# A change to a kernel

A Trainium2 kernel in raw Bass. Each change is traced through the code before it is run; then its result is given, and at the end why.

## The inputs

The reference program's inputs, by name, type and shape:

~~~text
x: float32 [16, 128, 256]
ctx_512: float32 [16, 128, 64]
L0_xattn_Wq: float32 [256, 256]
L0_xattn_Wkv_expand: float32 [512, 64]
L0_xattn_Wout: float32 [256, 256]
L0_ffn_gate_w: float32 [256, 32]
L0_ffn_w_gate: float32 [32, 256, 96]
L0_ffn_w_up: float32 [32, 256, 96]
L0_ffn_w_down: float32 [32, 96, 256]
~~~

## The kernel

This version passes the check below. Parts that the changes do not touch are left out, as marked.

~~~python
import itertools
from contextlib import ExitStack
import concourse.bass as bass
from concourse import mybir
F32 = mybir.dt.float32
BF16 = mybir.dt.bfloat16
I32 = mybir.dt.int32
ALU = mybir.AluOpType
ACT = mybir.ActivationFunctionType
ET = mybir.EngineType
AX_X = mybir.AxisListType.X
P = 128
NB, D = 16, 256
NH, HD = 16, 16
SEG, DIL = 64, 2
GR = SEG // DIL
NG = P // GR
PAIRS = D // 32
LAT = 64
NE, INTER, TOPK = 32, 96, 8
CAP = 2 * (NB * P * TOPK // NE)
XW = D + 2 * NE
QT = CAP // P
STRIDE = (QT + 1) * P
MAXB = NB * P * TOPK // P + NE
UN = 8
AHEAD = 3
TAB = MAXB + 2 * UN
LEAD = UN - 2
IDLE = 2 * UN + 2
XG_ROWS = NE * STRIDE + IDLE * P
Y_ROWS = NB * P * TOPK
YW = TOPK * D
YB = 10
LAST = (4, 4, 4, 2, 2)
GU = 2 * 2 * INTER
WX = GU + D
FAR = 65536.0
EPS = 1e-5
LOW = -87.3
FIRST_CONST = 4
B_CONST = FIRST_CONST + 23
N_CONST = 49
assert MAXB % UN == 0
class Steps:
    def __init__(self, sem, names):
        self.sem, self.names = sem, names.split()
    def at(self, tile, name):
        return len(self.names) * tile + self.names.index(name) + 1
def there(tile):
    return not isinstance(tile, int) or tile >= 0
ROOT = "veps"
def first_token(g):
    return SEG * (g // DIL) + g % DIL
def build(nc, x, ctx_in, wq, wkv, wout, gate_w, w_gate, w_up, w_down, out):
    stack = ExitStack()
    with stack:
        def sb(name, shape, dt=F32):
            return stack.enter_context(nc.sbuf_tensor(name, shape, dt))
        def sem(name):
            return stack.enter_context(nc.semaphore(name))
        xg = nc.dram_tensor("queues", (XG_ROWS, XW), F32).ap()
        yr = nc.dram_tensor("results", (Y_ROWS, D), F32).ap()
        bank = [stack.enter_context(nc.psum_tensor(f"bank{i}", [P, 512], F32)) for i in range(8)]
# ... lines 65 to 80 left out
        before = sb("before", [P, P], BF16)
# ... lines 82 to 160 left out
        xtT = sb("xtT", [P, 2, 2, P])
        th = sb("th", [P, 2, INTER])
        tg = sb("tg", [P, 2, INTER])
        hg = sb("hg", [P, 2, INTER])
        hT = sb("hT", [INTER, 2, P])
        wcol = sb("wcol", [P, UN, 2], I32)
        ys = sb("ys", [P, UN, D])
# ... lines 168 to 196 left out
        peH = Steps(sem("peH"), "count place table")
        dveH = Steps(sem("dveH"), "took nblk nblkb skipb cum past tp n n2 fe fx tg tw tx")
        peF = {n: sem(f"peF_{n}") for n in ("xT", "gu", "hT", "y")}
        actF = {n: sem(f"actF_{n}") for n in ("xT", "th", "y")}
        dveF = {n: sem(f"dveF_{n}") for n in ("w", "tg", "hg", "hT")}
        drained = sem("drained")
        paired = sem("paired")
# ... lines 204 to 222 left out
        def three_stages(eng, step, tables):
            def at(k, par):
                if isinstance(k, int):
                    step(*(t if 0 <= t < NB else None for t in (k, k - 1, k - 2)), par)
                else:
                    step(k, k - 1, k - 2, par)
# ... lines 229 to 237 left out
        def neighbours(engine, entries, most):
            return nc.values_load_multi_w_load_instructions(
                entries, engines=(engine,), min_val=0, max_val=most,
                skip_runtime_bounds_check_because="the tables hold rows and columns of these arrays only")[1]
        def pad_queues(eng, engine, first, last):
            for e0 in range(first, last, 8):
                rows = neighbours(engine, tab_p[0:1, e0:e0 + 8], NE * STRIDE - P)
                for r in rows:
                    eng.dma_start(xg[bass.ds(r, P), :], zeros[:, :]).then_inc(pad_zero, 16)
        def store(eng, b, first, last):
            for g in range(first, last):
                t0 = first_token(g)
                eng.dma_start(out[b, t0:t0 + DIL * (GR - 1) + 1:DIL, :],
                              fin[GR * g:GR * (g + 1), b % 4, :]).then_inc(stored[b % 4], 16)
        def combined(k):
            return wall[:, k * YW:(k + 1) * YW]
        @block.sync
        def _(sp):
            def load_x(g, b0, b1, s):
                t0 = first_token(g)
                sp.dma_start(xs[GR * g:GR * (g + 1), b0:b1, :],
                             x[b0:b1, t0:t0 + DIL * (GR - 1) + 1:DIL, :].rearrange("b i d -> i b d")
                             ).then_inc(s, 16)
# ... lines 261 to 286 left out
            def load_block(t, s, row):
                sp.dma_start(xt[:, s, :], xg[bass.ds(row, P), :]).then_inc(xt_in[s], 16)
            def rows_of(first):
                return neighbours(ET.SP, tab_x[0:1, bass.ds(first, UN)], XG_ROWS - P)
            for t, row in zip((0, 1), rows_of(0)[LEAD:]):
                load_block(t, t, row)
            for t, row in zip(range(2, UN + 2), rows_of(UN)):
                if t >= UN:
                    sp.wait_ge(peF["xT"], t - UN + 1)
                    sp.wait_ge(dveF["w"], t - UN + 1)
                load_block(t, t % UN, row)
            with sp.Fori(0, rounds) as j:
                rows = rows_of(j * UN + 2 * UN)
                for u in range(UN):
                    t = j * UN + u
                    turned = sp.snap(t + 3)
                    sp.wait_ge(peF["xT"], turned)
                    sp.wait_ge(dveF["w"], turned)
                    load_block(t, (u + 2) % UN, rows[u])
            sp.wait_ge(drained, 1)
            def load_results(b):
                r = b * P * TOPK
                sp.dma_start(combined(b % YB), yr[r:r + P * TOPK, :].rearrange("(p k) d -> p (k d)", k=TOPK)
                             ).then_inc(y_in[b % YB], 16)
# ... lines 311 to 321 left out
        def _(pool):
            n = 0
            def put(op, *args, **kw):
                nonlocal n
                if n:
                    pool.wait_ge(consts, n)
                op(*args, **kw).then_inc(consts, 1)
                n += 1
            def mask_x(a, par):
                if isinstance(a, int) and a in (0, 2):
                    pool.wait_ge(x_in[a // 2], 16 * NG)
                    pool.wait_ge(ctx_loaded[a // 2], 16)
                if there(a - 2):
                    pool.wait_ge(peA.sem, peA.at(a - 2, "o"))
                pool.tensor_tensor(gm[:, par, :], xs[:, bass.ds(a, 1), :].rearrange("p a d -> p (a d)"),
                                   own[:, :], ALU.mult).then_inc(poolA.sem, 1)
                pool.tensor_copy(ct[:, par, 0:LAT], cs[:, bass.ds(a, 1), :].rearrange("p a d -> p (a d)")
                                 ).then_inc(poolA.sem, 1)
# ... lines 340 to 367 left out
            def late_constants():
                put(pool.memset, zeros[:, 0:D + NE], 0.0)
                put(pool.memset, zeros[:, D + NE:XW].bitcast(I32), int(FAR))
                put(pool.memset, onesb[:, :], 1.0)
                put(pool.memset, ones32[:, :], 1.0)
# ... lines 373 to 393 left out
            def root_r(k):
                pool.wait_ge(dveN.sem, dveN.at(k, "vr"))
                pool.tensor_tensor(rz[:, 1:2], ve[:, 1:2], power[:, 1:2], ALU.pow
                                   ).then_inc(poolN.sem, 2 if isinstance(k, int) and k >= NB else 1)
            def root_a(k):
                pool.wait_ge(dveN.sem, dveN.at(k, "va"))
                pool.tensor_tensor(rz[:, 0:1], ve[:, 0:1], power[:, 0:1], ALU.pow
                                   ).then_inc(poolN.sem, 2 if isinstance(k, int) and k < 2 else 1)
            def step(a, b, r, par):
                if isinstance(a, int) and a == 0:
                    mask_x(1, 1)
                    root_a(0)
                    late_constants()
                    pool.wait_ge(consts, n)
                if a is not None and not (isinstance(a, int) and a >= NB - 2):
                    mask_x(a + 2, par)
                if isinstance(a, int) and a == 1:
                    for u in range(UN):
                        pool.indirect_dma_start(
# ... lines 413 to 419 left out
                if r is not None:
# ... lines 421 to 423 left out
                    for k in range(TOPK):
                        if k == 3 and not (isinstance(r, int) and r == NB - 1):
                            root_r(r + 3)
                        if k == 6 and not (isinstance(r, int) and r >= NB - 3):
                            root_a(r + 3)
                        pool.indirect_dma_start(
# ... lines 430 to 435 left out
            def touch():
                pool.tensor_tensor(pscrap[:, :], ident[0:1, 0:1], ident[0:1, 1:2], ALU.add).then_inc(held, 1)
# ... lines 438 to 441 left out
            with pool.Fori(0, rounds) as j:
                for u in range(UN):
                    pool.wait_ge(held, j * UN + (u + 1))
                    pool.wait_ge(actF["y"], j * UN + (u + 3))
                    touch()
                    pool.indirect_dma_start(
# ... lines 448 to 463 left out
        def _(pe):
# ... lines 465 to 480 left out
            def scores(b, g, par):
                m = g // 2
                pe.matmul(pS[g % 2][:, :], identb[:, :],
                          causal[:, :].unsqueeze(1).to_broadcast([P, 4, P]),
                          start=True, stop=False)
                pe.matmul(pS[g % 2][:, :], qS[:, g % 2, m, :], kP[:, par, m, :, :],
                          start=False, stop=True).then_inc((peS if g < 2 else peB).sem, 1)
            def turn_probs(b, g, bank_read):
                exp_done = actB if g else actE
                pe.wait_ge(exp_done.sem, exp_done.at(b, f"e{g}"))
                if bank_read is not None:
                    pe.wait_ge(*bank_read)
                for q in range(4):
                    ins = pe.transpose(pT[g % 2][:, q * P:(q + 1) * P], pr[:, g % 2, q, :], ident[:, :])
                ins.then_inc(peB.sem, 1)
            def values(b, g, par):
                pe.wait_ge(actB.sem, actB.at(b, f"T{g}"))
                m, s = g // 2, g % 2
                for q in range(4):
                    ins = pe.matmul(pO[32 * q:32 * q + 32, m * P:(m + 1) * P],
                                    vX[:, par, 4 * m + q, 2 * s:2 * s + 2, :].rearrange("p a c -> p (a c)"),
                                    prT[:, s, q, :], start=(s == 0), stop=(s == 1),
                                    tile_position=(0, 32 * q))
                ins.then_inc(peB.sem, 1)
            def front(a, par, r=None):
                if there(a - 1):
                    pe.wait_ge(dveA.sem, dveA.at(a - 1, "scale"))
                    pe.wait_ge(actA.sem, actA.at(a - 1, "v"))
# ... lines 509 to 519 left out
            def step(a, b, r, par):
# ... lines 521 to 526 left out
                if b is not None:
                    if there(b - 1):
                        pe.wait_ge(dveY.sem, dveY.at(b - 1, "add"))
                    values(b, 0, pb)
# ... lines 531 to 544 left out
                                           ident[:, :])
                    ins.then_inc(peR.sem, 1)
                if b is not None:
                    scores(b, 3, pb)
                    values(b, 1, pb)
                    turn_probs(b, 2, (actB.sem, actB.at(b, "T0")))
                if r is not None:
                    if a is not None:
                        pe.wait_ge(dveA.sem, dveA.at(a, "scale"))
                    pe.wait_ge(actX.sem, actX.at(r + 2, "r"))
                    for kk in range(2):
                        ins = pe.matmul(pA[:, 0:NE], xT[:, 1, kk, :], gw[:, kk, :],
                                        start=(kk == 0), stop=(kk == 1))
                    ins.then_inc(peR.sem, 1)
                if a is not None:
                    pe.wait_ge(actA.sem, actA.at(a, "cT"))
                    for m in range(2):
                        pe.matmul(pC[:, m * P:(m + 1) * P], wkvT[:, m * P:(m + 1) * P], cT[:, :],
                                  start=True, stop=True)
                    pe.matmul(pC[:, D:2 * D], cT[:, :], wkvT[:, D:2 * D], start=True, stop=True
                              ).then_inc(peA.sem, 1)
                if a is not None:
                    pe.wait_ge(dveN.sem, dveN.at(a, "x1"))
                    for kk in range(2):
                        ins = pe.transpose(pX[:, kk * P:(kk + 1) * P], x1[:, par, kk * P:(kk + 1) * P], ident[:, :])
                    ins.then_inc(peA.sem, 1)
                if b is not None:
                    values(b, 2, pb)
                if a is not None:
                    pe.wait_ge(actX.sem, actX.at(a, "a"))
                if a is not None:
                    for m in range(2):
                        for kk in range(2):
                            ins = pe.matmul(pX[:, m * P:(m + 1) * P], wqT[:, kk, m * P:(m + 1) * P],
                                            xT[:, 0, kk, :], start=(kk == 0), stop=(kk == 1))
                    ins.then_inc(peA.sem, 1)
                if r is not None:
                    pe.wait_ge(dveR.sem, dveR.at(r, "pickb"))
                    pe.matmul(pA[:, NE:2 * NE], before[:, :], pickb[:, :], start=True, stop=False)
                    pe.matmul(pA[:, NE:2 * NE], onesb[:, :], seen[:, :], start=False, stop=True
                              ).then_inc(peR.sem, 1)
                if b is not None:
                    turn_probs(b, 3, (actB.sem, actB.at(b, "T1")))
                if a is not None:
                    pe.wait_ge(dveK, a + 1)
                    pe.wait_ge(actA.sem, actA.at(a, "q"))
                    scores(a, 0, par)
                if a is not None and not (isinstance(a, int) and a == NB - 1):
                    front(a + 1, 1 - par, r)
                if b is not None:
                    values(b, 3, pb)
                if b is not None:
                    pe.wait_ge(dveB.sem, dveB.at(b, "rX"))
                    for m in range(2):
                        ins = pe.transpose(pO[:, D + m * P:D + (m + 1) * P],
                                           rX[:, 8 * m:8 * m + 8, :].rearrange("p h c -> p (h c)"), ident[:, :])
                    ins.then_inc(peB.sem, 1)
                if a is not None:
                    if b is not None:
                        pe.wait_ge(actB.sem, actB.at(b, "e3"))
                    scores(a, 1, par)
                if b is not None:
                    pe.wait_ge(dveB.sem, dveB.at(b, "oT"))
                    for kk in range(2):
                        ins = pe.matmul(pO[:, D:2 * D], oT[:, kk, :], woT[:, kk, :],
                                        start=(kk == 0), stop=(kk == 1))
                    ins.then_inc(peB.sem, 1)
            front(0, 0)
            pe.wait_ge(consts, B_CONST)
            def tables():
                pe.wait_ge(dveR.sem, dveR.at(NB - 1, "seen"))
                pe.wait_ge(actB.sem, actB.at(NB - 1, "T3"))
                pe.matmul(pW[0:NE, NE:NE + 1], seen[:, :], onesb[:, 0:1], start=True, stop=True
                          ).then_inc(peH.sem, 1)
                pe.wait_ge(dveH.sem, dveH.at(0, "skipb"))
                pe.matmul(pW[0:NE, NE + 1:NE + 2], upto[:, :], nblkb[:, :], start=True, stop=True)
                pe.matmul(pW[0:1, 96:96 + NE], took[:, :], ident[0:NE, 0:NE], start=True, stop=True)
                pe.matmul(pW[0:1, 130:131], nblkb[:, :], onesb[0:NE, 0:1], start=True, stop=True
                          ).then_inc(peH.sem, 1)
                pe.wait_ge(dveH.sem, dveH.at(0, "n"))
                pe.matmul(pW[0:1, 140:140 + TAB], onesb[0:NE, 0:1], past[:, :], start=True, stop=True)
                pe.matmul(pW[0:1, 326:326 + TAB], skipb[:, :], past[:, :], start=True, stop=True
                          ).then_inc(peH.sem, 1)
                pe.wait_ge(dveH.sem, dveH.at(0, "tx"))
            three_stages(pe, step, tables)
            pe.wait_ge(experts_loaded, 16 * 3 * (NE // 8))
            rounds = pe.value_load(tab_n[0:1, 0:1], min_val=1, max_val=MAXB // UN)
            def block_T(t, u, j):
                s = u % UN
                pe.wait_ge(xt_in[s], 16 * (j + (u // UN + 1)))
                if there(t - 2):
                    pe.wait_ge(actF["xT"], t - 1)
                for kk in range(2):
                    ins = pe.transpose(bank[u % 2][:, kk * P:(kk + 1) * P],
                                       xt[:, s, kk:D:2], ident[:, :])
                ins.then_inc(peF["xT"], 1)
            def gu(t, u, e):
                pe.wait_ge(actF["xT"], t + 1)
                if there(t - 2):
                    pe.wait_ge(dveF["hg"], t - 1)
                for kk in range(2):
                    ins = pe.matmul(bank[2 + u % 2][:, 0:2 * INTER].rearrange("p (g i) -> p g i", g=2),
                                    xtT[:, u % 2, kk, :],
                                    wall[:, bass.ds(e, GU)].rearrange(
                                        "p (g k i) -> p g k i", g=2, k=2)[:, :, kk, :],
                                    start=(kk == 0), stop=(kk == 1))
                ins.then_inc(peF["gu"], 1)
            def turn_h(t, u):
                pe.wait_ge(dveF["hg"], t + 1)
                pe.transpose(bank[4 + u % 2][0:INTER, 0:P], hg[:, u % 2, :], ident[:, :]
                             ).then_inc(peF["hT"], 1)
            def down(t, u, e):
                pe.wait_ge(dveF["hT"], t + 1)
                pe.wait_ge(actF["y"], t + 1)
                pe.matmul(bank[6 + u % 2][:, 0:D], hT[:, u % 2, :], wall[0:INTER, bass.ds(e, WX)][:, GU:WX],
                          start=True, stop=True).then_inc(peF["y"], 1)
            for t in range(3):
                block_T(t, t, 0)
            last_two = [nc.alloc_register(ET.PE, f"last_two{u}") for u in range(2)]
            carried = [bass.RuntimeValue.of_register_unchecked(r).with_bounds(min_val=0, max_val=(NE - 1) * WX) for r in last_two]
            for t, e in zip((0, 1), neighbours(ET.PE, tab_g[0:1, LEAD:UN], (NE - 1) * WX)):
                pe.reg_mov(last_two[t], e)
                gu(t, t, e)
            turn_h(0, 0)
            with pe.Fori(0, rounds) as j:
                e = neighbours(ET.PE, tab_g[0:1, bass.ds(j * UN + UN, UN)], (NE - 1) * WX)
                for u in range(UN):
                    t = j * UN + u
                    block_T(t + 3, u + 3, j)
                    gu(t + 2, u, e[u])
                    turn_h(t + 1, u + 1)
                    down(t, u, e[u - 2] if u >= 2 else carried[u])
                for u in range(2):
                    pe.reg_mov(last_two[u], e[UN - 2 + u])
            for b in range(NB):
                ps = bank[b % 8]
                if b >= 8:
                    pe.wait_ge(actC, b - 7)
                pe.wait_ge(y_in[b % YB], 16 * (b // YB + 1))
                for n in range(6, TOPK):
                    pe.matmul(ps[:, 0:D], ident[:, :], combined(b % YB)[:, n * D:(n + 1) * D],
                              start=(n == 6), stop=False)
                pe.wait_ge(pooled, b + 1)
                pe.matmul(ps[:, 0:D], ident[:, :], pair_z[:, b % 4, :], start=False, stop=False)
                pe.wait_ge(paired, b + 1)
                for n in range(2):
                    pe.matmul(ps[:, 0:D], ident[:, :], pair_y[:, b % 4, n * D:(n + 1) * D], start=False, stop=False)
                pe.wait_ge(kept, b + 1)
                pe.matmul(ps[:, 0:D], ident[:, :], xs[:, b, :], start=False, stop=True).then_inc(peC, 1)
        @block.scalar
        def _(act):
            act.dma_start(pr[:, 0, :, :].rearrange("p a b -> p (a b)").rearrange("p (m d) -> p m d", m=2),
                          wq.rearrange("(m p) d -> p m d", p=P)).then_inc(small_loaded, 16)
            act.dma_start(pr[:, 1, :, :].rearrange("p a b -> p (a b)").rearrange("p (m d) -> p m d", m=2),
                          wout.rearrange("(m p) d -> p m d", p=P)).then_inc(small_loaded, 16)
            act.dma_start(prT[:, 0, 0:2, :].rearrange("p a b -> p (a b)").rearrange("p (m l) -> p m l", m=4),
                          wkv.rearrange("(m p) l -> p m l", p=P)).then_inc(small_loaded, 16)
            act.dma_start(gw[:, :, :], gate_w.rearrange("(k p) e -> p k e", p=P)).then_inc(small_loaded, 16)
            act.wait_ge(consts, FIRST_CONST)
            act.wait_ge(wt_ps, 1)
            act.copy(wqT[:, :, :].rearrange("p a b -> p (a b)"), bank[4][:, :]).then_inc(wt_sb, 1)
            act.copy(woT[:, :, :].rearrange("p a b -> p (a b)"), bank[5][:, :]).then_inc(wt_sb, 1)
            act.copy(wkvT[0:LAT, :], bank[6][0:LAT, :]).then_inc(wt_sb, 1)
            def exps(b, g):
                max_done = dveB if g else dveM
                act.wait_ge(max_done.sem, max_done.at(b, f"m{g}"))
                for q in range(4):
                    hd = 8 * (g // 2) + 2 * q + g % 2
                    ins = act.activation(pr[:, g % 2, q, :], pS[g % 2][:, q * P:(q + 1) * P], ACT.Exp,
                                         bias=nmax[:, 4 * g + q:4 * g + q + 1], accum_out=den[:, hd:hd + 1])
                ins.then_inc((actB if g else actE).sem, 1)
            def probs_T(b, g):
                act.wait_ge(peB.sem, peB.at(b, f"T{g}"))
                act.copy(prT[:, g % 2, :, :].rearrange("p a b -> p (a b)"), pT[g % 2][:, :]).then_inc(actB.sem, 1)
            def flat2(t):
                return t.rearrange("p a b -> p (a b)")
            def exps_A(a):
                act.wait_ge(dveA.sem, dveA.at(a, "sub"))
                act.activation(flat2(eA[:, :, :]), flat2(sA[:, :, :]), ACT.Exp, scale=float(HD) ** -0.5
                               ).then_inc(actA.sem, 1)
            def turned_context(a):
                act.wait_ge(peA.sem, peA.at(a, "cT"))
                act.copy(cT[:, :], pC[:, 0:P]).then_inc(actA.sem, 1)
            def step(a, b, r, par):
                if b is not None:
                    exps(b, 1)
                    probs_T(b, 0)
                    probs_T(b, 1)
                    exps(b, 2)
                if r is not None:
                    act.wait_ge(peR.sem, peR.at(r, "x2T"))
                    act.copy(xT[:, 1, :, :].rearrange("p a b -> p (a b)"), pX[:, D:2 * D]
                             ).then_inc(actX.sem, 1 if a is not None else 2)
                if isinstance(a, int) and a == 0:
                    act.wait_ge(consts, B_CONST)
                if b is not None:
                    probs_T(b, 2)
                if a is not None:
                    act.wait_ge(peA.sem, peA.at(a, "x1T"))
                    act.copy(xT[:, 0, :, :].rearrange("p a b -> p (a b)"), pX[:, 0:D]
                             ).then_inc(actX.sem, 1 if r is not None else 2)
                if b is not None:
                    exps(b, 3)
                if r is not None:
                    act.wait_ge(dveR.sem, dveR.at(r, "clamp"))
                    act.activation(er[:, :], lc[:, :], ACT.Exp).then_inc(actR.sem, 1)
                if a is not None:
                    act.wait_ge(dveK, a + 1)
                    act.copy(vX[:, par, :, 0:4:3, :],
                             pC[:, D:2 * D].rearrange("p (j s c) -> p j s c", s=2, c=HD)).then_inc(actA.sem, 1)
                    act.wait_ge(peA.sem, peA.at(a, "q"))
                    for s in range(2):
                        ins = act.activation(flat2(qS[:, s, :, :]), pX[:, 0:D], ACT.Copy, scale=qmask[:, s:s + 1])
                    ins.then_inc(actA.sem, 1)
                if b is not None:
                    probs_T(b, 3)
                if a is not None and not (isinstance(a, int) and a == NB - 1):
                    turned_context(a + 1)
                if a is not None:
                    exps(a, 0)
                if b is not None:
                    act.wait_ge(peB.sem, peB.at(b, "rT"))
                    act.copy(flat2(rT[:, :, :]), pO[:, D:2 * D]).then_inc(actB.sem, 1)
                if a is not None and not (isinstance(a, int) and a == NB - 1):
                    exps_A(a + 1)
            turned_context(0)
            exps_A(0)
            three_stages(act, step, lambda: None)
            act.wait_ge(dveH.sem, dveH.at(0, "tp"))
            pad_queues(act, ET.Activation, NE // 2, NE)
            act.wait_ge(dveH.sem, dveH.at(0, "tx"))
            rounds = act.value_load(tab_n[0:1, 0:1], min_val=1, max_val=MAXB // UN)
            def block_T(t, u):
                act.wait_ge(peF["xT"], t + 1)
                if there(t - 2):
                    act.wait_ge(peF["gu"], t - 1)
                act.copy(xtT[:, u % 2, :, :].rearrange("p a b -> p (a b)"), bank[u % 2][:, 0:D]
                         ).then_inc(actF["xT"], 1)
            def tanh(t, u):
                act.wait_ge(peF["gu"], t + 1)
                if there(t - 2):
                    act.wait_ge(dveF["tg"], t - 1)
                act.activation(th[:, u % 2, :], bank[2 + u % 2][:, 0:INTER], ACT.Tanh, scale=0.5
                               ).then_inc(actF["th"], 1)
            def y(t, u):
                act.wait_ge(peF["y"], t + 1)
                act.wait_ge(dveF["w"], t + 1)
                act.activation(ys[:, u, :], bank[6 + u % 2][:, 0:D], ACT.Copy,
                               scale=wcol[:, u, 0:1].bitcast(F32)).then_inc(actF["y"], 1)
            for k in range(2):
                act.copy(spare[0:1, k:k + 1], tab_n[0:1, 0:1]).then_inc(actF["y"], 1)
            for t in range(3):
                block_T(t, t)
            for t in range(2):
                tanh(t, t)
            with act.Fori(0, rounds) as j:
                for u in range(UN):
                    t = j * UN + u
                    block_T(t + 3, u + 3)
                    tanh(t + 2, u)
                    y(t, u)
            b = 0
            for c, n in enumerate(LAST):
                for i in range(n):
                    if b >= 4:
                        act.wait_ge(stored[b % 4], 16 * NG * (b // 4))
                    act.wait_ge(dveC[c].sem, dveC[c].at(0, "r"))
                    act.activation(fin[:, b % 4, :], bank[b % 8][:, 0:D], ACT.Identity,
                                   bias=nb[:, c % 2, i:i + 1], scale=rs[:, c % 2, i:i + 1]).then_inc(actC, 1)
                    b += 1
                    act.wait_ge(actC, b)
                    store(act, b - 1, 0, 2)
        @block.vector
        def _(dve):
            def hold(k=0):
                return dve.memset(scrap[0:1, k:k + 1], 0.0)
            def stats(steps, t, names, i, src):
                dve.bn_stats(st6[:, i, :], src).then_inc(steps.sem, 1)
                dve.wait_ge(steps.sem, steps.at(t, names[0]))
                hold()
                dve.bn_aggr(mv[:, i, :], st6[:, i, :]).then_inc(steps.sem, 1)
            def variance(i0, i1):
                n = slice(i0, i1)
                var = mv[:, n, 1:2].rearrange("p n o -> p (n o)")
                return dve.tensor_scalar(ve[:, n], var, EPS, None, ALU.add)
            def scaled(dst, src, i):
                return dve.tensor_scalar(dst, src, mv[:, i, 0:1], rz[:, i:i + 1], ALU.subtract, ALU.mult)
            def xrow(t):
                return xs[:, bass.ds(t, 1), 0:D].rearrange("p t d -> p (t d)")
            def flat2(t):
                return t[:, :, :].rearrange("p a b -> p (a b)")
            def maxes(b, g):
                scores_done, steps = (peB if g > 1 else peS), (dveB if g else dveM)
                dve.wait_ge(scores_done.sem, scores_done.at(b, f"S{g}"))
                dve.tensor_reduce(nmax[:, 4 * g:4 * g + 4],
                                  pS[g % 2][:, :].rearrange("p (h k) -> p h k", h=4),
                                  AX_X, ALU.max, negate=True).then_inc(steps.sem, 1)
            def shifted_scores(a):
                dve.wait_ge(peA.sem, peA.at(a, "s"))
                scr = pA[:, D:2 * D].rearrange("p (j k) -> p j k", j=PAIRS)
                dve.tensor_reduce(mA[:, :], scr, AX_X, ALU.max).then_inc(dveA.sem, 1)
                dve.wait_ge(dveA.sem, dveA.at(a, "max"))
                dve.tensor_tensor(sA[:, :, :], scr, mA[:, :].unsqueeze(2).to_broadcast([P, PAIRS, GR]),
                                  ALU.subtract).then_inc(dveA.sem, 1)
            def turn_x(a, par):
                dve.wait_ge(poolA.sem, poolA.at(a, "gm"))
                dve.transpose(gT[:, :], gm[:, par, :]).then_inc(dveA.sem, 1)
            def keys(a, par):
                dve.wait_ge(peA.sem, peA.at(a, "kv"))
                for q in range(4):
                    rows = slice(32 * q, 32 * q + 32)
                    ins = dve.tensor_copy(kP[rows, par, :, q, :], pC[rows, 0:D].rearrange("p (m k) -> p m k", m=2))
                ins.then_inc(dveK, 1)
            def step(a, b, r, par):
                if a is not None:
                    A, s = (lambda name: dveA.at(a, name)), dveA.sem
                if b is not None:
                    B, v = (lambda name: dveB.at(b, name)), dveB.sem
                if r is not None:
                    R, t = (lambda name: dveR.at(r, name)), dveR.sem
                if b is not None:
                    maxes(b, 1)
                if a is not None:
                    dve.wait_ge(actA.sem, actA.at(a, "e"))
                    dve.tensor_reduce(dA[:, :], eA[:, :, :], AX_X, ALU.add).then_inc(s, 1)
                    dve.wait_ge(s, A("sum"))
                    dve.reciprocal(rA[:, :], dA[:, :]).then_inc(s, 1)
                    dve.transpose(flat2(eAT), flat2(eA)).then_inc(s, 1)
                if r is not None:
                    dve.wait_ge(peB.sem, peB.at(r, "y"))
                    dve.tensor_tensor(yB[:, :], pO[:, D:2 * D], x1[:, par, :], ALU.add).then_inc(dveY.sem, 1)
                    dve.wait_ge(dveY.sem, dveY.at(r, "add"))
                    stats(dveY, r, ("stats",), 1, yB[:, :])
                    dve.wait_ge(dveY.sem, dveY.at(r, "aggr"))
                    variance(1, 2).then_inc(dveN.sem, 1)
                if b is not None:
                    maxes(b, 2)
                if r is not None:
                    dve.wait_ge(poolN.sem, poolN.at(r + 2, "r"))
                    if there(r - 2):
                        dve.wait_ge(scattered[par], 16 * TOPK // 2 * (r - par))
                        dve.wait_ge(kept, r - 1)
# ... lines 887 to 901 left out
                if a is not None:
                    dve.wait_ge(poolN.sem, poolN.at(a, "a"))
                    scaled(x1[:, par, :], oA[:, :], 0).then_inc(dveN.sem, 1)
                if a is not None and not (isinstance(a, int) and a == NB - 1):
                    turn_x(a + 1, 1 - par)
                if a is not None and r is None:
                    if a == 0:
                        dve.wait_ge(consts, B_CONST)
                    keys(a, par)
                if r is not None:
                    if isinstance(r, int) and r == 0:
                        dve.wait_ge(consts, N_CONST)
                    dve.wait_ge(peR.sem, peR.at(r, "lg"))
                    lg = pA[:, 0:NE]
                    dve.tensor_reduce(top[:, :], lg, AX_X, ALU.max).then_inc(t, 1)
                    dve.wait_ge(t, R("top"))
                    dve.tensor_scalar(lc[:, :], lg, top[:, 0:1], LOW, ALU.subtract, ALU.max).then_inc(t, 1)
                    dve.wait_ge(t, R("clamp"))
                    hold()
                    dve.max(m8[:, :], lc[:, :]).then_inc(t, 1)
                    dve.wait_ge(t, R("m8"))
                    hold()
                    dve.match_replace(lr[:, :], m8[:, :], lc[:, :], 1.0).then_inc(t, 1)
                    dve.wait_ge(t, R("mr"))
                    dve.tensor_scalar(pickb[:, :], lr[:, :], 0.5, None, ALU.is_gt).then_inc(t, 1)
                    if a is not None:
                        keys(a, par)
                    dve.wait_ge(t, R("pickb"))
                    dve.tensor_tensor_scan(x2[:, par, D + NE:XW].bitcast(I32), ones32[:, :], pickb[:, :],
                                           row0[:, bass.ds(r, 1)], ALU.mult, ALU.add).then_inc(t, 1)
                    dve.wait_ge(actR.sem, actR.at(r, "e"))
                    dve.scalar_tensor_tensor(ew[:, :], er[:, :], 1.0, pickb[:, :], ALU.mult, ALU.mult,
                                             accum_out=es[:, :]).then_inc(t, 1)
                    dve.wait_ge(t, R("ew"))
                    dve.reciprocal(ri[:, :], es[:, :]).then_inc(t, 1)
                if r is not None:
                    dve.wait_ge(peR.sem, peR.at(r, "pos"))
                    pos = pA[:, NE:2 * NE]
                    dve.scalar_tensor_tensor(away[:, :], pos, -1.0, ufar[:, :], ALU.mult, ALU.add).then_inc(t, 1)
                    dve.scalar_tensor_tensor(fits[:, :], pos, float(CAP), pickb[:, :], ALU.is_lt, ALU.mult
                                             ).then_inc(t, 1)
                    dve.wait_ge(t, R("fits"))
                    dve.scalar_tensor_tensor(x2[:, par, D:D + NE],
                                             ew[:, :], ri[:, 0:1], fits[:, :], ALU.mult, ALU.mult).then_inc(t, 1)
                    dve.tensor_tensor(seen[:, :], seen[:, :], pickb[:, :], ALU.add).then_inc(t, 1)
                    dve.tensor_tensor(away[:, :], away[:, :], fits[:, :], ALU.mult).then_inc(t, 1)
                    dve.wait_ge(t, R("near8"))
                    hold()
                    dve.max(near[:, :], away[:, :]).then_inc(t, 1)
                if b is not None:
                    dve.wait_ge(actB.sem, actB.at(b, "e3"))
                    dve.reciprocal(rden[:, :], den[:, :]).then_inc(v, 1)
                    dve.wait_ge(v, B("inv"))
                    dve.tensor_copy(rX[:, :, :], rden[:, :].unsqueeze(2).to_broadcast([P, NH, HD])).then_inc(v, 1)
                if a is not None:
                    maxes(a, 0)
                if r is not None:
                    dve.wait_ge(t, R("near"))
                    dve.tensor_scalar(xidx[:, par, :], near[:, :], -1.0, FAR, ALU.mult, ALU.add).then_inc(t, 1)
                if a is not None and not (isinstance(a, int) and a == NB - 1):
                    shifted_scores(a + 1)
                if b is not None:
                    dve.wait_ge(actB.sem, actB.at(b, "rT"))
                    dve.tensor_tensor(flat2(oT), pO[:, 0:D], flat2(rT), ALU.mult).then_inc(v, 1)
            turn_x(0, 0)
            shifted_scores(0)
            def tables():
                H, s = (lambda name: dveH.at(0, name)), dveH.sem
                dve.wait_ge(peH.sem, peH.at(0, "count"))
                dve.tensor_scalar(took[:, :], pW[0:NE, NE:NE + 1], float(CAP), None, ALU.min).then_inc(s, 1)
                dve.wait_ge(s, H("took"))
                dve.tensor_scalar(junk[:, :], thr[:, :], took[:, 0:1], 0.0, ALU.is_lt, ALU.add,
                                  accum_out=nblk[:, :]).then_inc(s, 1)
                dve.wait_ge(s, H("nblk"))
                dve.tensor_copy(nblkb[:, :], nblk[:, :]).then_inc(s, 1)
                dve.tensor_scalar(skipb[:, :], nblk[:, :], -1.0, float(STRIDE // P), ALU.mult, ALU.add).then_inc(s, 1)
                dve.wait_ge(peH.sem, peH.at(0, "place"))
                dve.tensor_copy(cum[:, :], pW[0:NE, NE + 1:NE + 2]).then_inc(s, 1)
                dve.wait_ge(s, H("cum"))
                dve.tensor_scalar(past[:, :], blk[:, :], cum[:, 0:1], None, ALU.is_ge).then_inc(s, 1)
                dve.tensor_tensor(tab_p[0:1, :], pW[0:1, 96:96 + NE], eoff[0:1, :], ALU.add).then_inc(s, 1)
                dve.tensor_scalar(tjunk[:, :], blk[0:1, 0:MAXB:UN], pW[0:1, 130:131], 0.0, ALU.is_lt, ALU.add,
                                  accum_out=rnds[:, :]).then_inc(s, 1)
                dve.wait_ge(s, H("n"))
                dve.tensor_scalar(tab_n[0:1, :], rnds[:, :], 1.0, None, ALU.max).then_inc(s, 1)
                dve.wait_ge(peH.sem, peH.at(0, "table"))
                dve.tensor_scalar(tab_f[0:1, 0, :], pW[0:1, 140:140 + TAB], float(NE - 1), None, ALU.min
                                  ).then_inc(s, 1)
                dve.tensor_tensor(tab_f[0:1, 1, :], pW[0:1, 326:326 + TAB], blk[0:1, :], ALU.add).then_inc(s, 1)
                dve.wait_ge(s, H("fe"))
                for tab, first, times, plus in ((tab_g, LEAD, WX, 0), (tab_w, LEAD, 1, D)):
                    dve.tensor_scalar(tab[0:1, first:first + TAB], tab_f[0:1, 0, :], float(times), float(plus),
                                      ALU.mult, ALU.add).then_inc(s, 1)
                dve.wait_ge(s, H("fx"))
                dve.tensor_scalar(tab_x[0:1, LEAD:LEAD + TAB], tab_f[0:1, 1, :], float(P), None, ALU.mult
                                  ).then_inc(s, 1)
            three_stages(dve, step, tables)
            dve.wait_ge(dveH.sem, dveH.at(0, "tx"))
            rounds = dve.value_load(tab_n[0:1, 0:1], min_val=1, max_val=MAXB // UN)
            def weights(t, u, j, column):
                dve.wait_ge(xt_in[u % UN], 16 * (j + (u // UN + 1)))
                dve.wait_ge(y_out[u % UN], 16 * (j + (u // UN + 1)))
                pair = xt[:, u % UN, bass.ds(column, NE + 1)][:, 0:NE + 1:NE].bitcast(I32)
                dve.tensor_scalar(wcol[:, u % UN, :], pair, 0, None, ALU.bitwise_or).then_inc(dveF["w"], 1)
            def gate(t, u):
                if there(t - 2):
                    dve.wait_ge(peF["hT"], t - 1)
                dve.wait_ge(actF["th"], t + 1)
                ps = bank[2 + u % 2]
                dve.scalar_tensor_tensor(tg[:, u % 2, :], th[:, u % 2, :], 1.0, ps[:, 0:INTER], ALU.add, ALU.mult
                                         ).then_inc(dveF["tg"], 1)
                dve.wait_ge(dveF["tg"], t + 1)
                dve.scalar_tensor_tensor(hg[:, u % 2, :], tg[:, u % 2, :], 0.5, ps[:, INTER:2 * INTER],
                                         ALU.mult, ALU.mult).then_inc(dveF["hg"], 1)
            def h_T(t, u):
                dve.wait_ge(peF["hT"], t + 1)
                dve.tensor_copy(hT[:, u % 2, :], bank[4 + u % 2][0:INTER, 0:P]).then_inc(dveF["hT"], 1)
            for t, column in zip((0, 1), neighbours(ET.DVE, tab_w[0:1, 0:UN], D + NE - 1)[LEAD:]):
                weights(t, t, 0, column)
            for t in range(2):
                gate(t, t)
            h_T(0, 0)
            with dve.Fori(0, rounds) as j:
                columns = neighbours(ET.DVE, tab_w[0:1, bass.ds(j * UN + UN, UN)], D + NE - 1)
                for u in range(UN):
                    t = j * UN + u
                    weights(t + 2, u + 2, j, columns[u])
                    gate(t + 2, u)
                    h_T(t + 1, u + 1)
            for u in range(UN):
                dve.wait_ge(xt_in[u], rounds * 16 + (32 if u < 2 else 16))
                hold(2 + u)
            for u in range(UN):
                dve.wait_ge(y_out[u], rounds * 16 + 16)
                ins = hold(2 + UN + u)
            ins.then_inc(drained, 1)
            def pairs_of(b):
                dve.wait_ge(y_in[b % YB], 16 * (b // YB + 1))
                if b >= 4:
                    dve.wait_ge(peC, b - 3)
                yb = combined(b % YB)
                dve.tensor_tensor(pair_y[:, b % 4, :], yb[:, 0:2 * D], yb[:, 2 * D:4 * D], ALU.add).then_inc(paired, 1)
            ends = list(itertools.accumulate(LAST))
            for b in range(2):
                pairs_of(b)
            added = 2
            for c, n in enumerate(LAST):
                C, s = (lambda name: dveC[c].at(0, name)), dveC[c].sem
                first = ends[c] - n
                for i in range(n):
                    if added < NB:
                        pairs_of(added)
                        added += 1
                    dve.wait_ge(peC, first + i + 1)
                    stats(dveC[c], 0, (f"s{i}",), i, bank[(first + i) % 8][:, 0:D])
                dve.wait_ge(s, C(f"a{n - 1}"))
                variance(0, n).then_inc(s, 1)
                dve.wait_ge(poolG, c + 1)
                if c >= 2:
                    dve.wait_ge(actC, ends[c - 2])
                dve.scalar_tensor_tensor(nb[:, c % 2, 0:n], mv[:, 0:n, 0:1].rearrange("p n o -> p (n o)"), -1.0,
                                         rz[:, 0:n], ALU.mult, ALU.mult).then_inc(s, 1)
                dve.tensor_copy(rs[:, c % 2, 0:n], rz[:, 0:n]).then_inc(s, 1)
_INS = ["x", "ctx_512", "L0_xattn_Wq", "L0_xattn_Wkv_expand", "L0_xattn_Wout", "L0_ffn_gate_w",
        "L0_ffn_w_gate", "L0_ffn_w_up", "L0_ffn_w_down"]
def kernel(**inputs):
    import numpy as np
    import concourse.bacc as bacc
    from concourse.bass_utils import run_bass_kernel_spmd
    nc = bacc.Bacc("TRN2", target_bir_lowering=False, num_devices=1)
    arrays, args = {}, []
    for name in _INS:
        a = np.ascontiguousarray(inputs[name])
        arrays[f"in_{name}"] = a
        args.append(nc.dram_tensor(f"in_{name}", a.shape, mybir.dt.from_np(a.dtype), kind="ExternalInput").ap())
    out = nc.dram_tensor("out_0", (NB, P, D), F32, kind="ExternalOutput").ap()
    build(nc, *args, out)
    r = run_bass_kernel_spmd(nc, [arrays], core_ids=[0])
    return r.results[0]["out_0"]
~~~

## The check

Each version is built for the chip and then run in the instruction-level simulator with its race detector on. The run must end, and the outputs must be finite and agree with the reference within bounds. A version can fail by a data race, a semaphore race, a deadlock, NaN or inf, wrong values, a read of memory that it has not written, or a refusal by the build. The simulator fills memory that was never written with NaN and refuses most reads of bytes that still belong to an earlier tile.

## Change 1, to the kernel above

~~~diff
--- before.py
+++ after.py
@@ -632,7 +632,7 @@
             def block_T(t, u, j):
                 s = u % UN
                 pe.wait_ge(xt_in[s], 16 * (j + (u // UN + 1)))
-                if there(t - 2):
+                if isinstance(t, int) and t >= 2:
                     pe.wait_ge(actF["xT"], t - 1)
                 for kk in range(2):
                     ins = pe.transpose(bank[u % 2][:, kk * P:(kk + 1) * P],
@@ -640,8 +640,6 @@
                 ins.then_inc(peF["xT"], 1)
             def gu(t, u, e):
                 pe.wait_ge(actF["xT"], t + 1)
-                if there(t - 2):
-                    pe.wait_ge(dveF["hg"], t - 1)
                 for kk in range(2):
                     ins = pe.matmul(bank[2 + u % 2][:, 0:2 * INTER].rearrange("p (g i) -> p g i", g=2),
                                     xtT[:, u % 2, kk, :],
@@ -655,7 +653,6 @@
                              ).then_inc(peF["hT"], 1)
             def down(t, u, e):
                 pe.wait_ge(dveF["hT"], t + 1)
-                pe.wait_ge(actF["y"], t + 1)
                 pe.matmul(bank[6 + u % 2][:, 0:D], hT[:, u % 2, :], wall[0:INTER, bass.ds(e, WX)][:, GU:WX],
                           start=True, stop=True).then_inc(peF["y"], 1)
             for t in range(3):
@@ -776,19 +773,14 @@
             rounds = act.value_load(tab_n[0:1, 0:1], min_val=1, max_val=MAXB // UN)
             def block_T(t, u):
                 act.wait_ge(peF["xT"], t + 1)
-                if there(t - 2):
-                    act.wait_ge(peF["gu"], t - 1)
                 act.copy(xtT[:, u % 2, :, :].rearrange("p a b -> p (a b)"), bank[u % 2][:, 0:D]
                          ).then_inc(actF["xT"], 1)
             def tanh(t, u):
                 act.wait_ge(peF["gu"], t + 1)
-                if there(t - 2):
-                    act.wait_ge(dveF["tg"], t - 1)
                 act.activation(th[:, u % 2, :], bank[2 + u % 2][:, 0:INTER], ACT.Tanh, scale=0.5
                                ).then_inc(actF["th"], 1)
             def y(t, u):
                 act.wait_ge(peF["y"], t + 1)
-                act.wait_ge(dveF["w"], t + 1)
                 act.activation(ys[:, u, :], bank[6 + u % 2][:, 0:D], ACT.Copy,
                                scale=wcol[:, u, 0:1].bitcast(F32)).then_inc(actF["y"], 1)
             for k in range(2):
@@ -1004,8 +996,6 @@
                 pair = xt[:, u % UN, bass.ds(column, NE + 1)][:, 0:NE + 1:NE].bitcast(I32)
                 dve.tensor_scalar(wcol[:, u % UN, :], pair, 0, None, ALU.bitwise_or).then_inc(dveF["w"], 1)
             def gate(t, u):
-                if there(t - 2):
-                    dve.wait_ge(peF["hT"], t - 1)
                 dve.wait_ge(actF["th"], t + 1)
                 ps = bank[2 + u % 2]
                 dve.scalar_tensor_tensor(tg[:, u % 2, :], th[:, u % 2, :], 1.0, ps[:, 0:INTER], ALU.add, ALU.mult
~~~

### Trace

1. The diff, in order.
   - PE `block_T`: the wait on `actF["xT"]` now exists only for a Python int `t >= 2`. It guards `bank[0..1]`.
   - PE `gu`: loses the `dveF["hg"]` wait guarding `bank[2..3]`.
   - PE `down`: loses the `actF["y"]` wait guarding `bank[6..7]`.
   - ACT `block_T`: loses the `peF["gu"]` wait guarding the two slots of `xtT`.
   - ACT `tanh`: loses the `dveF["tg"]` wait guarding `th`.
   - ACT `y`: loses the `dveF["w"]` wait guarding `wcol`.
   - DVE `gate`: loses the `peF["hT"]` wait guarding `hg`.

2. Loop orders.
   - PE runs `block_T(t+3)`, `gu(t+2)`, `turn_h(t+1)`, `down(t)`.
   - ACT runs `block_T(t+3)`, `tanh(t+2)`, `y(t)`.
   - DVE runs `weights(t+2)`, `gate(t+2)`, `h_T(t+1)`.
   - The prologues differ: PE and ACT each run `block_T` for 0, 1, 2 before anything else of this phase.

3. PE `block_T`: can block t+3 overwrite `bank[(u+3)%2]` before block t+1 is copied out? One trip earlier, `gu(t+1)` waited `actF["xT"] >= t+2`, which covers copies 0 to t+1. At t=0, `gu(1)` waited for 2, covering block 3's overwrite of bank 1. Prologue block 2 is an int and keeps its wait for 1. Ordered everywhere.

4. PE `gu`: `gu(t+2)` overwrites the bank read by `tanh(t)` and `gate(t)`. One trip earlier, `turn_h(t)` waited `dveF["hg"] >= t+1`, and `gate(t)` itself waited on `th`. For `gu(2)`, prologue `turn_h(0)` waited for 1; at t=9, `turn_h(9)` waited for 10 before `gu(11)`. Blocks 0 and 1 use fresh banks in this phase. The removed wait was redundant.

5. PE `down`: `actF["y"]` begins with two counts, so the old `t+1` meant that `y(t-2)` was done. `gu(t+2)` precedes `down(t)` and waits `actF["xT"] >= t+3`, the ACT copy of block t+2. ACT issues that copy in trip t-1, after `y(t-2)` in trip t-2. The Trainium skill's PSUM page gives ScalarE a strict FIFO queue; with that in-order execution the read of bank `6+u%2` precedes the copy's increment. For `down(2)`, the wait for 5 covers block 4's copy, issued after `y(0)`. Nothing found here, subject to that engine order.

6. ACT `block_T` in the loop: copy t+3 overwrites the `xtT` slot read by `gu(t+1)`. The preceding trip's `tanh(t+1)` waited `peF["gu"] >= t+2`. At t=0, prologue `tanh(1)` waited for 2 before copy 3. The loop is covered.

7. ACT `block_T` in the prologue: what protects slot 0 at copy 2?
   - Old code: `there(0)` is true, so ACT waited `peF["gu"] >= 1`.
   - New code: only `act.wait_ge(peF["xT"], t + 1)`, value 3, remains. No `tanh` has run yet, because `for t in range(3): block_T(t)` precedes `tanh(0)`.
   - PE's third transpose supplies that 3, and PE issues all three before `gu(0, 0, e)`. Its retained `actF["xT"] >= 1` shows only that copy 0 wrote the slot, not that anyone read it.
   - `gu(0)` then reads `xtT[:, 0, kk, :]` in two matmuls, after PE also loads the `tab_g` entries.
   - Copy 2 writes `xtT[:, 0, :, :]`. No wait places `gu(0)` before it, and `gu(0)` waits only `actF["xT"] >= 1`, satisfied by copy 0. The write and the read are unordered in both directions.
   - This happens once, unconditionally. Copy 1 writes slot 1, its first use in this phase, so the conflict is blocks 0 and 2.

8. ACT `tanh`: `tanh(t+2)` waits for `gu(t+2)`, which PE issues after `turn_h(t)` has waited for `gate(t)`'s `hg`. The second gate instruction follows `dveF["tg"] >= t+1`, so the `th` read is finished.

9. ACT `y`: `y(t)` waits for `down(t)`, which waited `dveF["hT"] >= t+1`. DVE issues `weights(t)` before `h_T(t)`, and the skill lists VectorE as strict FIFO too, so `wcol` is written first.

10. DVE `gate`: `gate(t+2)` reuses the `hg` slot read by `turn_h(t)`; the preceding `h_T(t)` waited `peF["hT"] >= t+1`. Prologue gates 0 and 1 use separate slots, and `h_T(0)` precedes `gate(2)`.

11. Removed waits add no circular dependency, and no increment changed. The omitted lines do not enter the prologue conflict. The one fault is ACT's copy of block 2 into `xtT` slot 0, unordered against PE's `gu(0)` read. Wrong values could follow on some timings, but the missing order exists on every schedule, so the forecast is a data race.

Verdict before the run: it fails with a data race (chance of passing: 4 in 100).

### Result

The version failed with a data race.

~~~text
RaceCondition: Single-core race (core 0)
WRITE(xtT) without proper synchronization with prior op READ(xtT) which is PE instruction #2009, but this WRITE is only synchronized with PE instructions through #2008.
Prior Instruction I-2391 :  PE Matmult out=[dt.float32@bank2_set:[[512, 128], [1, 192]]] in=[dt.float32@wall_set:R[PE_tmp_2389][[20480, 128], [192, 2], [1, 96]], dt.float32@xtT_set:[[512, 128], [1, 128]]] start_tensor_calc=True stop_tensor_calc=False tile_size=(128, 128) tile_position=(0, 0) 
Current Instruction I-3454 : ACT TensorCopy wait:S[peF_xT]>=3 out=[dt.float32@xtT_set:[[512, 128], [1, 256]]] in=[dt.float32@bank0_set:[[512, 128], [1, 256]]]  update:S[actF_xT]++1
~~~

## Trying a fix

Step 7 found this. I-2391, PE #2009, is `gu(0)`'s first matmul reading `xtT` slot 0; I-3454 is ACT's copy of block 2, whose `peF_xT` >= 3 covers PE only through #2008. Only this integer-tile copy needs its `gu` wait back.

~~~diff
--- before.py
+++ after.py
@@ -774,4 +774,6 @@
             def block_T(t, u):
                 act.wait_ge(peF["xT"], t + 1)
+                if isinstance(t, int) and t >= 2:
+                    act.wait_ge(peF["gu"], t - 1)
                 act.copy(xtT[:, u % 2, :, :].rearrange("p a b -> p (a b)"), bank[u % 2][:, 0:D]
                          ).then_inc(actF["xT"], 1)
~~~

Copy 2 now waits for `peF["gu"]` >= 1, which the second matmul of `gu(0)` supplies after both reads of slot 0. No cycle arises: `gu(0)` and PE's block 2 each need only copy 0. Loop copies stay without the wait, since `tanh(t+1)` orders them. The remaining risk is a second race hidden by this one; the orders recounted for the banks, `th`, `wcol`, `hg` and `ys` make that unlikely. Chance of passing: 93 in 100.

The patched version passed the check.

The run confirms that the patch cures the race and shows no fault behind it; the patched version was not run on a chip. The `gu` wait of the loop copies stays removed. The forecast's "orders recounted" overreaches for `ys`, absent from the trace: DVE waits `y_out` in `weights(t)` before `h_T(t)`, `down(t)` waits for that, and `y(t)` for `down(t)`. That `y_out` counts the stores out of `ys` rests on left-out lines.

## Why change 1 failed

The rule that decides the case comes from the message: a write needs a wait, its own or an earlier one on its engine, that covers another engine's earlier read, and a wait on an increment issued before that read does not. Before the change, `there(0)` made the prologue copy of block 2 wait for `peF["gu"]` to reach 1, which `gu(0)` gives on its last matmul.

A chip would be exposed too: the Trainium skill's architecture page says that engines synchronize only through semaphores, and PE loads `tab_g` values between the transpose and `gu(0)`. Block 0's weights could then be multiplied with block 2's rows; this was not run.

The trace in hindsight. The forecast of a data race was right, and step 7 decided it. Two steps are loose: step 2 passes over ACT's two copies into `spare`, which come before its `block_T` calls, and the third transpose of step 7 is the third `block_T`, whose second `pe.transpose` gives the count. Step 9 accounts for `wcol` but not for `ys`, which the removed wait also ordered through `weights`. The patched version restores only the prologue wait, so its pass settles that the checker accepts the other removals together; for a chip, steps 5 and 9 still rest on in-order execution on ACT and DVE. The fault rests on no left-out line.

To carry over. When waits on a double-buffered slot are removed because other waits of the loop imply them, check the prologue separately: here it reuses slot 0 at block 2 before any `tanh` has run to supply the order.
